# A change to a kernel

A Trainium2 kernel in raw Bass. Each change is traced through the code before it is run; then its result is given, and at the end why.

## The inputs

From the reference program:

~~~python
kernel_name = 'mk_seq_preln_d1_jaxref_r8_fa7e70'
_drawn_inputs = setup_inputs
def setup_inputs(seed: int=0):
    np.random.seed(seed)
    _w = jnp.asarray
    def _L0_attn_setup():
        import jax, jax.numpy as jnp
        import numpy as np
        D = 128
        H = 16
        DH = D // H
        B, N = (4, 128)
        key = jax.random.key(seed)
        k0, k1, k2 = jax.random.split(key, 3)
        x = jax.random.normal(k0, (B, N, D), jnp.float32)
        Wkqv = jax.random.normal(k1, (H, D, 2 * D + DH), jnp.float32) * 0.02
        bkqv = jnp.zeros((H, 2 * D + DH), jnp.float32)
        Wp = jax.random.normal(k2, (D, D), jnp.float32) * 0.02
        bp = jnp.zeros((D,), jnp.float32)
        return {'x': x, 'Wkqv': Wkqv, 'bkqv': bkqv, 'Wp': Wp, 'bp': bp}
    _L0_attn_in = _L0_attn_setup()
    def _L0_ffn_setup():
        import jax, jax.numpy as jnp
        import numpy as np
        B, S, H = (2, 256, 128)
        E_ROUTED = 8
        TOP_K = 2
        I = 256
        key = jax.random.key(seed)
        ks = jax.random.split(key, 9)
        s = 0.02
        return {'x': jax.random.normal(ks[0], (B, S, H), dtype=jnp.float32), 'shared_gate': jax.random.normal(ks[1], (I, H), dtype=jnp.float32) * s, 'shared_up': jax.random.normal(ks[2], (I, H), dtype=jnp.float32) * s, 'shared_down': jax.random.normal(ks[3], (H, I), dtype=jnp.float32) * s, 'gate_w': jax.random.normal(ks[4], (E_ROUTED, H, I), dtype=jnp.float32) * s, 'up_w': jax.random.normal(ks[5], (E_ROUTED, H, I), dtype=jnp.float32) * s, 'down_w': jax.random.normal(ks[6], (E_ROUTED, I, H), dtype=jnp.float32) * s, 'router_w': jax.random.normal(ks[7], (E_ROUTED, H), dtype=jnp.float32) * s, 'routing_bias': jnp.zeros((E_ROUTED,), dtype=jnp.float32)}
    _L0_ffn_in = _L0_ffn_setup()
    _d = {'L0_attn_x': _L0_attn_in['x'], 'L0_attn_Wkqv': _L0_attn_in['Wkqv'], 'L0_attn_bkqv': _L0_attn_in['bkqv'], 'L0_attn_Wp': _L0_attn_in['Wp'], 'L0_attn_bp': _L0_attn_in['bp'], 'L0_ffn_shared_gate': _L0_ffn_in['shared_gate'], 'L0_ffn_shared_up': _L0_ffn_in['shared_up'], 'L0_ffn_shared_down': _L0_ffn_in['shared_down'], 'L0_ffn_gate_w': _L0_ffn_in['gate_w'], 'L0_ffn_up_w': _L0_ffn_in['up_w'], 'L0_ffn_down_w': _L0_ffn_in['down_w'], 'L0_ffn_router_w': _L0_ffn_in['router_w'], 'L0_ffn_routing_bias': _L0_ffn_in['routing_bias']}
    _x0 = _d['L0_attn_x']
    _d['L0_attn_x'] = jax.random.normal(jax.random.fold_in(jax.random.key(seed), 1), (8, 512, 128), dtype=_x0.dtype)
    del _x0
    return _d
def setup_inputs(seed=0):
    import zlib
    import numpy as np
    out = dict(_drawn_inputs(seed))
    spreads = {'L0_attn_bkqv': (0.0, 0.351), 'L0_attn_bp': (0.0, 0.1), 'L0_ffn_routing_bias': (0.0, 0.8)}
    factors = {'L0_attn_Wkqv': 8.0,
     'L0_ffn_shared_gate': 6.671,
     'L0_ffn_shared_up': 6.474,
     'L0_ffn_shared_down': 6.428,
     'L0_ffn_gate_w': 8.0,
     'L0_ffn_up_w': 8.0,
     'L0_ffn_down_w': 8.0,
     'L0_ffn_router_w': 8.0}
    for name, (base, spread) in spreads.items():
        noise = np.random.default_rng([zlib.crc32(name.encode()), seed]).standard_normal(out[name].shape)
        drawn = base * np.exp(spread * noise) if base else spread * noise
        out[name] = jnp.asarray(drawn.astype(out[name].dtype))
    for name, factor in factors.items():
        out[name] = (out[name] * factor).astype(out[name].dtype)
    return out
~~~

## The kernel

This version passes the check below. Parts that the changes do not touch are left out, as marked.

~~~python
import concourse.bass as bass
from concourse import mybir
import numpy as np
from contextlib import ExitStack
F32 = mybir.dt.float32
F32R = mybir.dt.float32r
BF16 = mybir.dt.bfloat16
F16 = mybir.dt.float16
I32 = mybir.dt.int32
ALU = mybir.AluOpType
ACT = mybir.ActivationFunctionType
AX = mybir.AxisListType
P = 128
B, N, D = 8, 512, 128
H, DH = 16, 8
E, I = 8, 256
TB = N // P
TOK = B * N
# ... lines 19 to 24 left out
EW = 2 * I + 2 * D
# ... lines 26 to 29 left out
def f(ap):
    return ap.bitcast(F32)
def seg(i, n, width=None):
    width = n if width is None else width
    return slice(i * n, i * n + width) if isinstance(i, int) else bass.ds(i * n, width)
# ... lines 35 to 38 left out
def positive(value):
    return not isinstance(value, int) or value > 0
# ... lines 41 to 43 left out
def loop(eng, turns, body):
    body(0)
    with eng.Fori(1, turns) as t:
        body(t)
class Chain:
    def __init__(self, eng, sem, turn, per):
        self.eng, self.sem, self.base, self.n, self.per = eng, sem, turn * per, 0, per
    def link(self, ins):
        ins.then_inc(self.sem, 1)
        self.n += 1
        self.eng.wait_ge(self.sem, self.base + self.n)
    def end(self):
        assert self.n == self.per, (self.n, self.per)
def rsqrt_steps(nc, link, v, y, t):
# ... lines 58 to 60 left out
    for _ in range(4):
        link(nc.vector.tensor_tensor(t, y, y, ALU.mult))
        link(nc.vector.tensor_tensor(t, t, v, ALU.mult))
        link(nc.vector.tensor_scalar(t, t, -0.5, 1.5, ALU.mult, ALU.add))
        link(nc.vector.tensor_tensor(y, y, t, ALU.mult))
RSQRT_LINKS = 3 + 4 * 4
class Mem:
    def __init__(self, nc, io):
        (self.x, self.Wkqv, self.bkqv, self.Wp, self.bp, self.shared_gate, self.shared_up, self.shared_down, self.gate_w,
         self.up_w, self.down_w, self.router_w, self.routing_bias, self.out, self.w_dram) = io
# ... lines 71 to 76 stand in the diff
        self.bv_bc = sb("bv_bc", [P, H, DH], F32)
        self.bp_bc = sb("bp_bc", [P, D], F32)
        self.rb_bc = sb("rb_bc", [P, E], F32)
        self.order = sb("order", [P, TILES, E], F32)
        self.x_sb = sb("x_sb", [P, TILES, D], F32)
# ... lines 82 to 87 stand in the diff
        self.ml = sb("ml", [P, H, D], F32R)
        self.bq = sb("bq", [P, H], F32)
        self.wv = sb("wv", [P, H * DH], F32)
        self.wp = sb("wp", [P, D], F32)
        self.rwT = sb("rwT", [P, E], F32)
        self.wraw = sb("wraw", [P, 2, EW], F32)
        self.wh = [sb(f"wh{s}", [P, EW], F32R) for s in range(2)]
        self.wl = [sb(f"wl{s}", [P, EW], F32R) for s in range(2)]
        self.psum = [nc.alloc_psum_tensor(f"bank{i}", [P, 512], F32) for i in range(8)]
        self.o_sb = sb("o_sb", [P, TILES, H * V1], F32)
def prepare(nc, m, ctx):
    sb, sem = tiles(nc, ctx), nc.alloc_semaphore
# ... lines 100 to 125 left out
    dve_chain = sem("dve_chain0")
    with nc.Block() as block:
        @block.sync
        def _(sp):
            sp.dma_start(bias_rows[:, :], m.bkqv).then_inc(small_loaded, 16)
            sp.dma_start(rw_rows[:, :], m.router_w).then_inc(small_loaded, 16)
            sp.dma_start(m.bv_bc[:, :, :], m.bkqv[:, 2 * D:KQV].partition_broadcast(P)).then_inc(small_loaded, 16)
            sp.dma_start(m.bp_bc[:, :], m.bp.partition_broadcast(P)).then_inc(small_loaded, 16)
            sp.dma_start(m.rb_bc[:, :], m.routing_bias.partition_broadcast(P)).then_inc(small_loaded, 16)
            sp.dma_start(m.wp[:, :], m.Wp).then_inc(small_loaded, 16)
            for n in range(H // HG):
                if n >= 2:
                    sp.wait_ge(m_done, (n - 1) * HG)
                    sp.wait_ge(wv_copied, n - 1)
                sp.dma_start(wst[:, n % 2, :, :], m.Wkqv[n * HG:(n + 1) * HG, :, :].rearrange("h d e -> d h e")).then_inc(head_loaded[n % 2], 16)
            sp.wait_ge(small_loaded, 16 * 6)
        @block.scalar
        def _(act):
            with act.Fori(0, B) as b:
                act.dma_start(m.x_sb[:, bass.ds(b * TB, TB), :], m.x[bass.ds(b, 1), :, :].rearrange("b (t p) d -> p (b t) d", p=P)).then_inc(x_loaded, 16)
# ... lines 146 to 150 left out
            nc.scalar.activation(m.rwT[:, :], m.psum[6][:, H:H + E], ACT.Copy).then_inc(bias_copied, 1)
            def turn(t):
                for k in range(4):
                    act.wait_ge(w_T, t * 4 + k + 1)
                    if positive(t * 4 + k - 1):
                        act.wait_ge(m_done, t * 4 + k - 1)
                    nc.scalar.activation(wT[:, k % 2, :], m.psum[k % 2][:, 0:2 * D], ACT.Copy).then_inc(w_copied, 1)
                    act.wait_ge(m_done, t * 4 + k + 1)
                    nc.scalar.activation(m.mh[:, bass.ds(t * 4 + k, 1), :], m.psum[2 + k % 2][:, 0:D], ACT.Copy, scale=SCALE).then_inc(mh_ready, 1)
            loop(act, H // (2 * HG), turn)
            for k in range(2):
                act.wait_ge(shared_T, k + 1)
                nc.scalar.activation(m.wraw[:, 0, k * 512:min(EW, k * 512 + 512)], m.psum[4 + k][:, 0:min(512, EW - k * 512)], ACT.Copy).then_inc(shared_copied, 1)
            act.wait_ge(x_loaded, 16 * B)
# ... lines 165 to 170 stand in the diff
            pool.wait_ge(consts, 3)
            for t in (m.ident, m.ident_b):
                nc.gpsimd.affine_select(out=t[:, :], in_=t[:, :], compare_op=ALU.not_equal, fill=1.0, base=0, pattern=[[-1, P]], channel_multiplier=1).then_inc(ident_made, 1)
            nc.gpsimd.affine_select(out=m.mask_b[:, :], in_=m.mask_b[:, :], compare_op=ALU.is_ge, fill=MASKED, base=0, pattern=[[-1, P]], channel_multiplier=1)
            nc.gpsimd.memset(m.v_sb[:, :, :], 0.0).then_inc(consts, 1)
            pool.wait_ge(consts, 4)
            nc.gpsimd.memset(m.v_sb[:, :, :].rearrange("p t (h c k) -> p (t h) c k", c=V1, k=PARTS)[:, :, DH, 0], 1.0)
            for e in range(E):
                nc.gpsimd.memset(m.order[:, :, e], float(E - e))
            for n in range(H // HG):
                pool.wait_ge(head_loaded[n % 2], n // 2 * 16 + 16)
                nc.gpsimd.tensor_copy(m.wv[:, seg(n, HG * DH)].rearrange("p (h d) -> p h d", h=HG), wst[:, n % 2, :, 2 * D:KQV]).then_inc(wv_copied, 1)
        @block.vector
        def _(dve):
            dve.wait_ge(x_loaded, 16 * B)
            for t in range(TILES):
                nc.vector.bn_stats(bn[:, t, :], m.x_sb[:, t, :]).then_inc(dve_chain, 1)
            for t in range(TILES):
                dve.wait_ge(dve_chain, t + 1)
                last = nc.vector.bn_aggr(m.stats[:, t, :], bn[:, t, :])
            last.then_inc(dve_chain, 1)
            dve.wait_ge(dve_chain, TILES + 1)
# ... lines 193 to 197 left out
            def turn(t):
                for k in range(4):
                    dve.wait_ge(mh_ready, t * 4 + k + 1)
                    ps = m.psum[2 + k % 2]
                    nc.vector.scalar_tensor_tensor(out=m.ml[:, bass.ds(t * 4 + k, 1), :], in0=ps[:, 0:D], scalar=SCALE, in1=f(m.mh[:, bass.ds(t * 4 + k, 1), :]), op0=ALU.mult, op1=ALU.subtract)
                    nc.vector.tensor_scalar(m.bq[:, bass.ds(t * 4 + k, 1)], ps[:, D:D + 1], SCALE, None, ALU.mult).then_inc(ml_ready, 1)
            loop(dve, H // (2 * HG), turn)
        @block.tensor
        def _(pe):
# ... lines 207 to 209 left out
            nc.tensor.transpose(m.psum[6][:, H:H + E], rw_rows[:, :], m.ident[0:E, 0:E]).then_inc(bias_T, 1)
            pe.wait_ge(bias_copied, 1)
            def turn(t):
                for k in range(4):
                    s, j = k // HG, k % HG
                    if j == 0:
                        pe.wait_ge(head_loaded[s], t * 16 + 16)
                    if positive(t * 4 + k - 1):
                        pe.wait_ge(w_copied, t * 4 + k - 1)
                    for c in range(2):
                        last = nc.tensor.transpose(m.psum[k % 2][:, c * D:(c + 1) * D], wst[:, s, j, c * D:(c + 1) * D], m.ident[:, :])
                    last.then_inc(w_T, 1)
                    pe.wait_ge(w_copied, t * 4 + k + 1)
                    if positive(t * 4 + k - 1):
                        pe.wait_ge(ml_ready, t * 4 + k - 1)
                    nc.tensor.matmul(m.psum[2 + k % 2][:, 0:D], wT[:, k % 2, D:2 * D], wT[:, k % 2, 0:D], start=True, stop=True)
                    nc.tensor.matmul(m.psum[2 + k % 2][:, D:D + 1], wT[:, k % 2, 0:D], bqT[:, bass.ds(t * 4 + k, 1)], start=True, stop=True).then_inc(m_done, 1)
            loop(pe, H // (2 * HG), turn)
            pe.wait_ge(shared_loaded, 48)
            for k in range(6):
# ... lines 230 to 232 left out
                last = nc.tensor.transpose(nc_out, src, m.ident[:, :])
                if k in (3, 5):
                    last.then_inc(shared_T, 1)
def first_norm(nc, m, ctx):
    sb, sem = tiles(nc, ctx), nc.alloc_semaphore
    xn = sb("xn", [P, 2, TB, D], F32)
# ... lines 239 to 246 stand in the diff
            def turn(t):
                c = Chain(dve, dve_chain, t, 2 * (2 * PARTS - 1))
                for s in range(2):
                    b = t * 2 + s
                    if positive(b - 1):
                        dve.wait_ge(x_T, b - 1)
                    for i in range(TB):
                        last = nc.vector.tensor_scalar(xn[:, s, i, :], m.x_sb[:, bass.ds(b * TB + i, 1), :], m.stats[:, bass.ds(b * TB + i, 1), 0], m.rstd[:, bass.ds(b * TB + i, 1)], ALU.subtract, ALU.mult)
                    last.then_inc(xn_ready, 1)
                for s in range(2):
                    b = t * 2 + s
                    dve.wait_ge(xst_ready, b + 1)
                    dve.wait_ge(xh_ready, b + 1)
                    nc.vector.tensor_tensor(m.xl[:, seg(b, N)], xst[:, s, :], f(m.xh[:, seg(b, N)]), ALU.subtract).then_inc(xl_ready, 1)
                for s in range(2):
                    b = t * 2 + s
                    dve.wait_ge(v_done, b + 1)
# ... lines 264 to 266 left out
                    for k in range(PARTS - 1):
                        c.link(nc.vector.tensor_copy(parts[:, :, :, :, k], v32[:, :, :, :]))
                        c.link(nc.vector.tensor_tensor(v32[:, :, :, :], v32[:, :, :, :], parts[:, :, :, :, k], ALU.subtract))
                    nc.vector.tensor_copy(parts[:, :, :, :, PARTS - 1], v32[:, :, :, :]).then_inc(v_ready, 1)
                    dve.wait_ge(v_ready, b + 1)
                c.end()
            loop(dve, B // 2, turn)
        @block.gpsimd
        def _(pool):
# ... lines 276 to 281 stand in the diff
                for s in range(2):
                    b = t * 2 + s
                    act.wait_ge(x_T, b + 1)
                    if positive(b - 1):
                        act.wait_ge(v_done, b - 1)
                    if positive(b - 1):
                        act.wait_ge(xl_ready, b - 1)
                    nc.scalar.activation(xst[:, s, :], m.psum[s][:, :], ACT.Copy).then_inc(xst_ready, 1)
                    nc.scalar.activation(m.xh[:, seg(b, N)], m.psum[s][:, :], ACT.Copy).then_inc(xh_ready, 1)
            loop(act, B // 2, turn)
        @block.tensor
        def _(pe):
            def turn(t):
                for s in range(2):
                    b = t * 2 + s
                    pe.wait_ge(xn_ready, b + 1)
                    if positive(b - 1):
                        pe.wait_ge(xh_ready, b - 1)
                    for i in range(TB):
                        last = nc.tensor.transpose(m.psum[s][:, i * P:(i + 1) * P], xn[:, s, i, :], m.ident[:, :])
                    last.then_inc(x_T, 1)
                for s in range(2):
                    b = t * 2 + s
                    pe.wait_ge(xst_ready, b + 1)
                    if positive(b - 1):
                        pe.wait_ge(v_ready, b - 1)
                    for i in range(TB):
# ... lines 309 to 317 stand in the diff
    bst = sb("bst", [P, 2], F32)
    vst = sb("vst", [P, 2, TB, VC], BF16)
    qh = [sb(f"qh{k}", [P, N], F32R) for k in range(2)]
    ql = [sb(f"ql{k}", [P, N], F32R) for k in range(2)]
    nmax = sb("nmax", [P, 3, 2], F32)
    p_sb = [sb(f"p_sb{k}", [P, N], F32) for k in range(3)]
    pTh = [sb(f"pTh{k}", [P, N], F16) for k in range(6)]
# ... lines 325 to 357 left out
        with nc.Fori(3, TURNS, engines=(eng.engine,), hint_back_edge=True) as turn:
# ... lines 359 to 361 left out
    with nc.Block() as block:
        @block.gpsimd
        def _(pool):
# ... lines 365 to 371 left out
            def stage_v(turn, k):
# ... lines 373 to 375 left out
                nc.gpsimd.tensor_copy(vst[:, k, :, :], m.v_sb[:, seg(b, TB), seg(h, VC)]).then_inc(v_staged, 1)
# ... lines 377 to 388 left out
        def _(pe):
# ... lines 390 to 437 left out
        def _(act):
            def emit(stage, u, g, turn, r):
                k, j = r // SH, r % SH
                if stage == "q" and j == 0:
# ... lines 442 to 444 left out
                    nc.scalar.activation(qh[k][:, :], m.psum[Q_BANK][:, :], ACT.Identity, bias=bst[:, k:k + 1]).then_inc(qh_ready, 1)
# ... lines 446 to 453 left out
                if stage == "t":
# ... lines 455 to 458 left out
                    nc.scalar.activation(pTh[r][:, 0:w], m.psum[T_BANK[r % 3]][:, 0:w], ACT.Copy, scale=LIFT).then_inc(pTh_ready, 1)
            run(act, ACT_STAGES, emit)
        @block.vector
        def _(dve):
            def emit(stage, u, g, turn, r):
                k, j = r // SH, r % SH
                if stage == "q" and j == 0:
# ... lines 466 to 468 left out
                    nc.vector.scalar_tensor_tensor(out=ql[k][:, :], in0=m.psum[Q_BANK][:, :], scalar=bst[:, k:k + 1], in1=f(qh[k][:, :]), op0=ALU.add, op1=ALU.subtract).then_inc(ql_ready, 1)
# ... lines 470 to 476 left out
                if stage == "t":
# ... lines 478 to 481 left out
                    nc.vector.scalar_tensor_tensor(out=pTl[r][:, 0:w], in0=m.psum[T_BANK[r % 3]][:, 0:w], scalar=LIFT, in1=pTh[r][:, 0:w], op0=ALU.mult, op1=ALU.subtract).then_inc(pTl_ready, 1)
                if stage == "o" and j == SH - 1:
# ... lines 484 to 486 left out
                    nc.vector.tensor_reduce(out=m.o_sb[:, seg(b, TB), seg(h, V1)], in_=m.psum[O_BANK][:, 0:TB * VC].rearrange("p (t c k) -> p t c k", t=TB, k=PARTS), axis=AX.X, op=ALU.add).then_inc(o_ready, 1)
            run(dve, DVE_STAGES, emit)
def after_attention(nc, m, ctx):
    sb, sem = tiles(nc, ctx), nc.alloc_semaphore
    rinv = sb("rinv", [P, TILES, H], F32)
    on = sb("on", [P, 2, TB, D], F32)
# ... lines 493 to 498 left out
    lg = sb("lg", [P, TILES, E], F32)
    ex = sb("ex", [P, TILES, E], F32)
    pr = sb("pr", [P, TILES, E], F32)
    p2 = sb("p2", [P, TILES, E], F32)
    eq = sb("eq", [P, TILES, E], F32)
    sel = sb("sel", [P, 2, TILES, E], F32)
    top = sb("top", [P, 4, TILES], F32)
# ... lines 506 to 514 stand in the diff
        @block.vector
        def _(dve):
            c = Chain(dve, dve_chain, 0, CHAIN3)
            c.link(nc.vector.reciprocal(rinv[:, :, :], m.o_sb[:, :, :].rearrange("p t (h d) -> p t h d", h=H)[:, :, :, DH]))
            def norm_o(t):
                for s in range(2):
# ... lines 521 to 523 left out
                    nc.vector.tensor_tensor(on[:, s, :, :].rearrange("p t (h d) -> p t h d", h=H), o[:, :, :, 0:DH],
                                            rinv[:, seg(t * 2 + s, TB), :].unsqueeze(3).to_broadcast([P, TB, H, DH]), ALU.mult).then_inc(on_ready, 1)
            def residual(t):
                for s in range(2):
                    dve.wait_ge(proj_done, t * 2 + s + 1)
                    xs = m.x_sb[:, seg(t * 2 + s, TB), :]
                    nc.vector.tensor_tensor(xs, bank(1, s)[:, :].rearrange("p (t d) -> p t d", t=TB), xs, ALU.add).then_inc(x_added, 1)
# ... lines 531 to 535 left out
            for i in range(TILES):
                if i % TB == 0:
                    dve.wait_ge(x_added, i // TB + 1)
                nc.vector.bn_stats(bn[:, i, :], m.x_sb[:, i, :]).then_inc(bn_chain, 1)
            for i in range(TILES):
                dve.wait_ge(bn_chain, i + 1)
# ... lines 542 to 553 left out
            def low_and_logits(t):
                for s in range(2):
                    dve.wait_ge(hst_ready, t * 2 + s + 1)
                    dve.wait_ge(hh_ready, t * 2 + s + 1)
                    nc.vector.tensor_tensor(m.xl[:, seg(t * 2 + s, N)], hst[:, s, :], f(m.xh[:, seg(t * 2 + s, N)]), ALU.subtract).then_inc(hl_ready, 1)
                for s in range(2):
                    dve.wait_ge(logits_done, t * 2 + s + 1)
                    nc.vector.tensor_tensor(lg[:, seg(t * 2 + s, TB), :], bank(2, s)[:, 0:TB * E].rearrange("p (t e) -> p t e", e=E),
                                            m.rb_bc[:, :].unsqueeze(1).to_broadcast([P, TB, E]), ALU.add).then_inc(lg_ready, 1)
# ... lines 563 to 567 left out
            dve.wait_ge(ex_ready, 1)
# ... lines 569 to 588 left out
        def _(pe):
# ... lines 590 to 609 left out
            def turn(t):
                for s in range(2):
                    pe.wait_ge(hn_ready, t * 2 + s + 1)
                    if positive(t * 2 + s - 1):
                        pe.wait_ge(hh_ready, t * 2 + s - 1)
                    else:
                        pe.wait_ge(onT_ready, B)
                    for i in range(TB):
                        last = nc.tensor.transpose(bank(0, s)[:, i * P:(i + 1) * P], hn[:, s, i, :], m.ident[:, :])
                    last.then_inc(h_T, 1)
                for s in range(2):
                    pe.wait_ge(hst_ready, t * 2 + s + 1)
                    if positive(t * 2 + s - 1):
                        pe.wait_ge(lg_ready, t * 2 + s - 1)
                    for i in range(TB):
                        last = nc.tensor.matmul(bank(2, s)[:, i * E:(i + 1) * E], hst[:, s, i * P:(i + 1) * P], m.rwT[:, :], start=True, stop=True)
                    last.then_inc(logits_done, 1)
            loop(pe, B // 2, turn)
            pe.wait_ge(w_ready, 1)
            for g in range(WT_GROUPS):
                nc.tensor.transpose(bank(3, g)[:, 0:P], w_sb[:, seg(g, P // E), :].rearrange("p t e -> p (t e)"), m.ident[:, :]).then_inc(w_T2, 1)
        @block.scalar
        def _(act):
            def copy_o(t):
                for s in range(2):
# ... lines 635 to 637 left out
                    nc.scalar.activation(onT[:, s, :], bank(0, s)[:, :], ACT.Copy).then_inc(onT_ready, 1)
            loop(act, B // 2, copy_o)
            def turn(t):
                for s in range(2):
                    act.wait_ge(h_T, t * 2 + s + 1)
                    if positive(t * 2 + s - 1):
                        act.wait_ge(hl_ready, t * 2 + s - 1)
                    if positive(t * 2 + s - 1):
                        act.wait_ge(logits_done, t * 2 + s - 1)
                    nc.scalar.activation(hst[:, s, :], bank(0, s)[:, :], ACT.Copy).then_inc(hst_ready, 1)
                    nc.scalar.activation(m.xh[:, seg(t * 2 + s, N)], bank(0, s)[:, :], ACT.Copy).then_inc(hh_ready, 1)
            loop(act, B // 2, turn)
            act.wait_ge(lg_ready, B)
            nc.scalar.activation(ex[:, :, :], lg[:, :, :], ACT.Exp, scale=-1.0).then_inc(ex_ready, 1)
# ... lines 652 to 657 stand in the diff
                sp.wait_ge(wT_ready, g + 1)
                sp.dma_start(m.w_dram[g * P:(g + 1) * P, :], wT_sb[:, g, :]).then_inc(w_stored, 16)
            sp.wait_ge(w_stored, 16 * WT_GROUPS)
WT_GROUPS = TILES * E // P
CHAIN3 = 1 + 1 + 1 + RSQRT_LINKS + 2 + 11 + 4
# ... lines 663 to 671 stand in the diff
    yst = sb("yst", [P, 2, N], F32)
    out_sb = sb("out_sb", [P, 2, TB, D], F32)
    w_loaded = [sem(f"w_loaded{s}") for s in range(2)]
# ... lines 675 to 718 stand in the diff
            with sp.Fori(1, E // 2) as q:
                load(q * 2, q * 2 + 1, 1)
                load(q * 2 + 1, q * 2 + 2, 0)
            def turn(t):
                for s in range(2):
                    sp.wait_ge(out_ready, t * 2 + s + 1)
                    sp.dma_start(m.out[bass.ds(t * 2 + s, 1), :, :].rearrange("b (t p) d -> p (b t) d", p=P), out_sb[:, s, :, :]).then_inc(out_stored, 16)
            loop(sp, B // 2, turn)
# ... lines 727 to 772 stand in the diff
                    nc.tensor.matmul(m.psum[YB][:, :], w_h, gul[par][k][:, :], start=False, stop=False)
                    last = nc.tensor.matmul(m.psum[YB][:, :], w_l, guh[par][k][:, :], start=False, stop=(k == 1))
# ... lines 775 to 786 stand in the diff
                        bank = m.psum[banks[k]][:, :]
                        nc.tensor.matmul(bank, w_h, x_h, start=True, stop=False)
                        nc.tensor.matmul(bank, w_h, x_l, start=False, stop=False)
                        last = nc.tensor.matmul(bank, w_l, x_h, start=False, stop=True)
                    last.then_inc(gate_up, 1)
                if isinstance(b, int) and b == 0:
                    if positive(p):
                        down(1 - slot, nb - 1, 1)
                else:
                    down(slot, nb - 1, 1 - par)
            sweep(pe, one)
            down(0, BATCHES - 1, 1)
            def turn(t):
                for s in range(2):
                    pe.wait_ge(yst_ready, t * 2 + s + 1)
                    if positive(t * 2):
                        pe.wait_ge(out_ready, t * 2)
                    for i in range(TB):
                        last = nc.tensor.transpose(m.psum[5 + s][:, i * P:(i + 1) * P], yst[:, s, i * P:(i + 1) * P], m.ident[:, :])
                    last.then_inc(y_T, 1)
            loop(pe, B // 2, turn)
        @block.scalar
        def _(act):
            def one(p, slot, b, par):
                nb = p * B + b
                for k in range(2):
# ... lines 813 to 819 stand in the diff
                    act.wait_ge(gu_ready, n + 1)
# ... lines 821 to 827 stand in the diff
                    if positive(t * 2):
                        act.wait_ge(y_T, t * 2)
                    nc.scalar.activation(yst[:, s, :], y[:, seg(t * 2 + s, N)], ACT.Copy).then_inc(yst_ready, 1)
# ... lines 831 to 868 stand in the diff
                    if positive(t * 32):
                        dve.wait_ge(out_stored, t * 32)
                    nc.vector.tensor_tensor(out_sb[:, s, :, :], m.psum[5 + s][:, :].rearrange("p (t d) -> p t d", t=TB), m.x_sb[:, seg(t * 2 + s, TB), :], ALU.add).then_inc(out_ready, 1)
            loop(dve, B // 2, turn)
def layer(nc, io):
    m = Mem(nc, io)
    for phase in (prepare, first_norm, attention, after_attention, experts):
        with ExitStack() as ctx:
            phase(nc, m, ctx)
_INS = {"L0_attn_x": "x", "L0_attn_Wkqv": "Wkqv", "L0_attn_bkqv": "bkqv", "L0_attn_Wp": "Wp", "L0_attn_bp": "bp",
# ... lines 879 to 895 left out
~~~

## The check

Each version is built for the chip and then run in the instruction-level simulator with its race detector on. The run must end, and the outputs must be finite and agree with the reference within bounds. A version can fail by a data race, a semaphore race, a deadlock, NaN or inf, wrong values, a read of memory that it has not written, or a refusal by the build. The simulator fills memory that was never written with NaN and refuses most reads of bytes that still belong to an earlier tile. The race detector takes semaphore waits and drains, with what follows from them, as order. Queue order serves between TensorE's matmuls and transposes, except in the row-tile case below; on another engine it does not order a compute instruction's write after an earlier compute instruction's read, whatever the distance. It also counts as data races, when nothing orders them, two engines on one PSUM bank and 32-partition quadrant, reads included; two matmuls from different row tiles of one tiling mode into one bank and quadrant; and two Pool instructions in which different Q7 cores both read or both write the same 16 partitions, the cores being counted from each operand's start partition. A wait on an engine's compute instruction covers its earlier compute instructions. Most reads of SBUF or PSUM bytes last written under another tensor's name are refused, padding included.

## Change 1, to the kernel above

~~~diff
--- before.py
+++ after.py
@@ -71,6 +71,7 @@
         sb = nc.alloc_sbuf_tensor
         self.carrier = sb("carrier", [P, 64], F32)
         self.carriers = 0
+        self.one = sb("one", [P, 1], F32)
         self.ident = sb("ident", [P, P], F32)
         self.ident_b = sb("ident_b", [P, P], BF16)
         self.mask_b = sb("mask_b", [P, P], BF16)
@@ -82,6 +83,7 @@
         self.xh = sb("xh", [P, TOK], F32R)
         self.xl = sb("xl", [P, TOK], F32R)
         self.v_sb = sb("v_sb", [P, TILES, H * VC], BF16)
+        self.y = self.v_sb[:, :, :].rearrange("p t c -> p (t c)")[:, 0:2 * TOK].bitcast(F32)
         self.stats = sb("stats", [P, TILES, 2], F32)
         self.rstd = sb("rstd", [P, TILES], F32)
         self.mh = sb("mh", [P, H, D], F32R)
@@ -165,6 +167,7 @@
         @block.gpsimd
         def _(pool):
             nc.gpsimd.memset(m.carrier[:, 0:1], 0.0)
+            nc.gpsimd.memset(m.one[:, :], 1.0)
             nc.gpsimd.memset(m.ident[:, :], 0.0).then_inc(consts, 1)
             nc.gpsimd.memset(m.ident_b[:, :], 0.0).then_inc(consts, 1)
             nc.gpsimd.memset(m.mask_b[:, :], 0.0).then_inc(consts, 1)
@@ -239,8 +242,8 @@
     xst = sb("xst", [P, 2, N], F32)
     v32 = sb("v32", [P, TB, H, DH], F32)
     dve_chain = sem("dve_chain1")
-    xn_ready, x_T, xst_ready, xh_ready, xl_ready, v_done, v_ready, xb_done = (
-        sem(n) for n in ("xn_ready", "x_T", "xst_ready", "xh_ready", "xl_ready", "v_done", "v_ready", "xb_done"))
+    xn_ready, x_T, xst_ready, xh_ready, xl_ready, v_done, v_ready, xb_done, shared_split = (
+        sem(n) for n in ("xn_ready", "x_T", "xst_ready", "xh_ready", "xl_ready", "v_done", "v_ready", "xb_done", "shared_split"))
     with nc.Block() as block:
         @block.vector
         def _(dve):
@@ -276,6 +279,10 @@
             pool.wait_ge(xn_ready, B)
             nc.gpsimd.tensor_tensor(m.x_sb[:, :, :], m.x_sb[:, :, :], m.bp_bc[:, :].unsqueeze(1).to_broadcast([P, TILES, D]), ALU.add).then_inc(xb_done, 1)
             pool.wait_ge(xb_done, 1)
+            nc.gpsimd.tensor_tensor(m.wh[0][:, :], m.wraw[:, 0, :], m.carrier[:, 0:1].to_broadcast([P, EW]), ALU.add).then_inc(shared_split, 1)
+            pool.wait_ge(shared_split, 1)
+            nc.gpsimd.tensor_tensor(m.wl[0][:, :], m.wraw[:, 0, :], f(m.wh[0][:, :]), ALU.subtract).then_inc(shared_split, 1)
+            pool.wait_ge(shared_split, 2)
         @block.scalar
         def _(act):
             def turn(t):
@@ -309,9 +316,9 @@
                         last = nc.tensor.matmul(m.psum[2 + s][:, i * P:(i + 1) * P], xst[:, s, i * P:(i + 1) * P], m.wv[:, :], start=True, stop=True)
                     last.then_inc(v_done, 1)
             loop(pe, B // 2, turn)
-PE_STAGES = (("s", 3), ("t", 5), ("o", 8), ("q", 0))
-ACT_STAGES = (("t", 6), ("q", 1), ("s", 4))
-DVE_STAGES = (("q", 2), ("o", 9), ("t", 7), ("s", 3))
+PE_STAGES = (("s", 3), ("t", 5), ("q", 0), ("o", 8))
+ACT_STAGES = (("q", 1), ("s", 4), ("t", 5))
+DVE_STAGES = (("q", 2), ("o", 9), ("s", 4), ("t", 7))
 def attention(nc, m, ctx):
     sb, sem = tiles(nc, ctx), nc.alloc_semaphore
     mst = sb("mst", [P, 2, 2 * D], F32R)
@@ -506,9 +513,9 @@
     w_sb = sb("w_sb", [P, TILES, E], F32)
     wT_sb = sb("wT_sb", [P, WT_GROUPS, P], F32)
     names = ("on_ready", "on_T", "onT_ready", "proj_done", "x_added", "hn_ready", "h_T", "hst_ready", "hh_ready", "hl_ready",
-             "logits_done", "lg_ready", "ex_ready", "w_ready", "w_T2", "wT_ready", "w_stored", "bn_chain", "dve_chain3")
+             "logits_done", "lg_ready", "ex_ready", "w_ready", "w_T2", "wT_ready", "w_stored", "bn_chain", "dve_chain3", "y_zero")
     (on_ready, on_T, onT_ready, proj_done, x_added, hn_ready, h_T, hst_ready, hh_ready, hl_ready,
-     logits_done, lg_ready, ex_ready, w_ready, w_T2, wT_ready, w_stored, bn_chain, dve_chain) = (sem(n) for n in names)
+     logits_done, lg_ready, ex_ready, w_ready, w_T2, wT_ready, w_stored, bn_chain, dve_chain, y_zero) = (sem(n) for n in names)
     def bank(kind, s):
         return m.psum[kind * 2 + s]
     with nc.Block() as block:
@@ -652,6 +659,10 @@
             for g in range(WT_GROUPS):
                 act.wait_ge(w_T2, g + 1)
                 nc.scalar.activation(wT_sb[:, g, :], bank(3, g)[:, 0:P], ACT.Copy).then_inc(wT_ready, 1)
+        @block.gpsimd
+        def _(pool):
+            nc.gpsimd.memset(m.y, 0.0).then_inc(y_zero, 1)
+            pool.wait_ge(y_zero, 1)
         @block.sync
         def _(sp):
             for g in range(WT_GROUPS):
@@ -663,9 +674,9 @@
 def experts(nc, m, ctx):
     sb, sem = tiles(nc, ctx), nc.alloc_semaphore
     wbc = [sb(f"wbc{s}", [P, TOK], F32) for s in range(2)]
-    y = m.v_sb[:, :, :].rearrange("p t c -> p (t c)")[:, 0:2 * TOK].bitcast(F32)
+    y = m.y
     sg = sb("sg", [P, 2, N], F32)
-    su = sb("su", [P, 2, N], F32)
+    yw = sb("yw", [P, 2, N], F32)
     gu = [sb(f"gu{s}", [P, 2, N], F32) for s in range(2)]
     guh = [[sb(f"guh{s}{k}", [P, N], F32R) for k in range(2)] for s in range(2)]
     gul = [[sb(f"gul{s}{k}", [P, N], F32R) for k in range(2)] for s in range(2)]
@@ -675,44 +686,44 @@
     wbc_loaded = [sem(f"wbc_loaded{s}") for s in range(2)]
     wh_ready = sem("wh_ready")
     w_split = sem("w_split")
-    ones_made = sem("ones_made")
-    y_zero = sem("y_zero")
     gate_up = sem("gate_up")
     silu_ready = sem("silu_ready")
-    su_ready = sem("su_ready")
     gu_ready = sem("gu_ready")
     guh_ready = sem("guh_ready")
-    gul_ready = sem("gul_ready")
+    gul_ready = [sem(f"gul_ready{k}") for k in range(2)]
     down_done = sem("down_done")
+    yw_ready = sem("yw_ready")
     y_added = sem("y_added")
     yst_ready, y_T, out_ready, out_stored = (sem(n) for n in ("yst_ready", "y_T", "out_ready", "out_stored"))
     GB, UB, YB = (0, 1), (2, 3), 4
     BATCHES = (E + 1) * B
     def sweep(eng, one, between=None):
-        def expert(p, slot):
+        def expert(p, slot, last=False):
             for par in range(2):
-                one(p, slot, 0 + par, par)
-            if between:
-                between(p, slot)
+                one(p, slot, par, par)
+            if between and not last:
+                between(p + 1, 1 - slot)
             with eng.Fori(1, B // 2) as j:
                 for par in range(2):
                     one(p, slot, j * 2 + par, par)
         expert(0, 0)
-        with eng.Fori(0, E // 2) as q:
+        with eng.Fori(0, E // 2 - 1) as q:
             expert(q * 2 + 1, 1)
             expert(q * 2 + 2, 0)
+        expert(E - 1, 1)
+        expert(E, 0, last=True)
     with nc.Block() as block:
         @block.sync
         def _(sp):
             def load(e, p, slot):
-                if positive(p - 1):
-                    sp.wait_ge(w_split, p - 1)
+                if positive(p - 2):
+                    sp.wait_ge(w_split, p - 2)
                 ei = slice(e, e + 1) if isinstance(e, int) else bass.ds(e, 1)
                 sp.dma_start(m.wraw[:, slot, 0:I], m.gate_w[ei, :, :].rearrange("e h i -> h (e i)")).then_inc(w_loaded[slot], 16)
                 sp.dma_start(m.wraw[:, slot, I:2 * I], m.up_w[ei, :, :].rearrange("e h i -> h (e i)")).then_inc(w_loaded[slot], 16)
                 sp.dma_start(m.wraw[:, slot, 2 * I:EW].rearrange("p (k d) -> p k d", k=2), m.down_w[ei, :, :].rearrange("e (k p) d -> p (e k) d", p=P)).then_inc(w_loaded[slot], 16)
-                if positive((p - 1) * 2 * B):
-                    sp.wait_ge(gu_ready, (p - 1) * 2 * B)
+                if positive(p - 2):
+                    sp.wait_ge(yw_ready, (p - 1) * B)
                 sp.dma_start(wbc[slot][:, :].rearrange("p (t n) -> p t n", n=P), m.w_dram.rearrange("(t e) n -> e t n", e=E)[ei, :, :].rearrange("e t n -> (e t) n").partition_broadcast(P)).then_inc(wbc_loaded[slot], 16)
             load(0, 1, 1)
             load(1, 2, 0)
@@ -727,46 +738,32 @@
             sp.wait_ge(out_stored, 16 * B)
         @block.gpsimd
         def _(pool):
-            def split(p, slot):
-                if positive(p):
-                    if positive((p - 1) * B):
-                        pool.wait_ge(down_done, (p - 1) * B)
-                    pool.wait_ge(w_loaded[slot], ((p - 1) // 2) * 48 + 48)
-                nc.gpsimd.tensor_tensor(m.wh[slot][:, :], m.wraw[:, slot, :], m.carrier[:, 0:1].to_broadcast([P, EW]), ALU.add).then_inc(wh_ready, 1)
-                pool.wait_ge(wh_ready, p + 1)
-                nc.gpsimd.tensor_tensor(m.wl[slot][:, :], m.wraw[:, slot, :], f(m.wh[slot][:, :]), ALU.subtract).then_inc(w_split, 1)
             def one(p, slot, b, par):
                 nb = p * B + b
-                for k in range(2):
-                    pool.wait_ge(guh_ready, nb * 2 + k + 1)
-                    if positive(nb - 1):
-                        pool.wait_ge(down_done, nb - 1)
-                    nc.gpsimd.tensor_tensor(gul[par][k][:, :], gu[par][:, k, :], f(guh[par][k][:, :]), ALU.subtract).then_inc(gul_ready, 1)
-            nc.gpsimd.memset(wbc[0][:, :], 1.0).then_inc(ones_made, 1)
-            pool.wait_ge(ones_made, 1)
-            nc.gpsimd.memset(y, 0.0).then_inc(y_zero, 1)
-            split(0, 0)
-            def expert(p, slot, last=False):
-                for par in range(2):
-                    one(p, slot, par, par)
-                if not last:
-                    split(p + 1, 1 - slot)
-                with pool.Fori(1, B // 2) as j:
-                    for par in range(2):
-                        one(p, slot, j * 2 + par, par)
-            expert(0, 0)
-            with pool.Fori(0, E // 2 - 1) as q:
-                expert(q * 2 + 1, 1)
-                expert(q * 2 + 2, 0)
-            expert(E - 1, 1)
-            expert(E, 0, last=True)
+                pool.wait_ge(guh_ready, nb * 2 + 2)
+                if positive(nb - 1):
+                    pool.wait_ge(down_done, nb - 1)
+                if positive(nb):
+                    pool.wait_ge(yw_ready, nb)
+                if positive(nb - 1):
+                    pool.wait_ge(y_added, nb - 1)
+                nc.gpsimd.tensor_tensor(gul[par][1][:, :], gu[par][:, 1, :], f(guh[par][1][:, :]), ALU.subtract).then_inc(gul_ready[1], 1)
+                if positive(nb):
+                    before = b - 1 if not isinstance(b, int) or b > 0 else B - 1
+                    ys = y[:, seg(before, N)]
+                    nc.gpsimd.tensor_tensor(ys, ys, yw[:, 1 - par, :], ALU.add).then_inc(y_added, 1)
+            sweep(pool, one)
+            pool.wait_ge(yw_ready, BATCHES)
+            pool.wait_ge(y_added, BATCHES - 1)
+            ys = y[:, seg(B - 1, N)]
+            nc.gpsimd.tensor_tensor(ys, ys, yw[:, 1, :], ALU.add).then_inc(y_added, 1)
         @block.tensor
         def _(pe):
             def down(slot, n_batch, par):
                 if positive(n_batch):
-                    pe.wait_ge(y_added, n_batch)
+                    pe.wait_ge(yw_ready, n_batch)
                 for k in range(2):
-                    pe.wait_ge(gul_ready, n_batch * 2 + k + 1)
+                    pe.wait_ge(gul_ready[k], n_batch + 1)
                     w_h = m.wh[slot][:, 2 * I + k * D:2 * I + (k + 1) * D]
                     w_l = m.wl[slot][:, 2 * I + k * D:2 * I + (k + 1) * D]
                     nc.tensor.matmul(m.psum[YB][:, :], w_h, guh[par][k][:, :], start=(k == 0), stop=False)
@@ -775,12 +772,12 @@
                 last.then_inc(down_done, 1)
             def one(p, slot, b, par):
                 nb = p * B + b
-                if isinstance(b, int) and b == 0:
-                    pe.wait_ge(w_split, p + 1)
+                if isinstance(b, int) and b == 0 and positive(p):
+                    pe.wait_ge(w_split, p)
                 x_h, x_l = m.xh[:, seg(b, N)], m.xl[:, seg(b, N)]
                 for k in range(2):
                     if positive(nb * 2 + k - 1):
-                        pe.wait_ge(su_ready, nb * 2 + k - 1)
+                        pe.wait_ge(gu_ready, nb * 2 + k - 1)
                     for c, banks in ((0, GB), (1, UB)):
                         w_h = m.wh[slot][:, c * I + k * P:c * I + (k + 1) * P]
                         w_l = m.wl[slot][:, c * I + k * P:c * I + (k + 1) * P]
@@ -813,7 +810,7 @@
                     n = nb * 2 + k
                     act.wait_ge(gate_up, n + 1)
                     if positive(n - 1):
-                        act.wait_ge(su_ready, n - 1)
+                        act.wait_ge(gu_ready, n - 1)
                     nc.scalar.activation(sg[:, k, :], m.psum[GB[k]][:, :], ACT.Silu).then_inc(silu_ready, 1)
                 for k in range(2):
                     n = nb * 2 + k
@@ -821,7 +818,12 @@
                     if positive(nb - 1):
                         act.wait_ge(down_done, nb - 1)
                     nc.scalar.activation(guh[par][k][:, :], gu[par][:, k, :], ACT.Copy).then_inc(guh_ready, 1)
-            sweep(act, one)
+            def split_high(p, slot):
+                act.wait_ge(w_loaded[slot], (p - 1) // 2 * 48 + 48)
+                if positive(p - 1):
+                    act.wait_ge(down_done, (p - 1) * B)
+                nc.scalar.activation(m.wh[slot][:, :], m.wraw[:, slot, :], ACT.Copy).then_inc(wh_ready, 1)
+            sweep(act, one, split_high)
             def turn(t):
                 for s in range(2):
                     act.wait_ge(y_added, BATCHES)
@@ -831,38 +833,38 @@
             loop(act, B // 2, turn)
         @block.vector
         def _(dve):
-            def add_y(nb, b):
+            def weigh_y(p, slot, nb, b, par):
                 dve.wait_ge(down_done, nb + 1)
-                if isinstance(nb, int) and nb == 0:
-                    dve.wait_ge(y_zero, 1)
-                ys = y[:, seg(b, N)]
-                nc.vector.tensor_tensor(ys, m.psum[YB][:, :], ys, ALU.add).then_inc(y_added, 1)
+                if isinstance(b, int) and b == 0 and positive(p):
+                    dve.wait_ge(wbc_loaded[slot], ((p - 1) // 2) * 16 + 16)
+                if positive(nb - 1):
+                    dve.wait_ge(y_added, nb - 1)
+                weights = wbc[slot][:, seg(b, N)]
+                if isinstance(p, int) and p == 0:
+                    weights = m.one[:, :].to_broadcast([P, N])
+                nc.vector.tensor_tensor(yw[:, par, :], m.psum[YB][:, :], weights, ALU.mult).then_inc(yw_ready, 1)
             def one(p, slot, b, par):
                 nb = p * B + b
-                if isinstance(b, int) and b == 0:
-                    if isinstance(p, int) and p == 0:
-                        dve.wait_ge(ones_made, 1)
-                    else:
-                        dve.wait_ge(wbc_loaded[slot], ((p - 1) // 2) * 16 + 16)
                 for k in range(2):
                     n = nb * 2 + k
                     dve.wait_ge(silu_ready, n + 1)
-                    if positive(n - 1):
-                        dve.wait_ge(gu_ready, n - 1)
-                    nc.vector.tensor_tensor(su[:, k, :], m.psum[UB[k]][:, :], sg[:, k, :], ALU.mult).then_inc(su_ready, 1)
-                for k in range(2):
-                    n = nb * 2 + k
-                    dve.wait_ge(su_ready, n + 1)
-                    if positive(n - 3):
-                        dve.wait_ge(gul_ready, n - 3)
-                    nc.vector.tensor_tensor(gu[par][:, k, :], su[:, k, :], wbc[slot][:, seg(b, N)], ALU.mult).then_inc(gu_ready, 1)
+                    if positive(nb - 1):
+                        dve.wait_ge(gul_ready[k], nb - 1)
+                    nc.vector.tensor_tensor(gu[par][:, k, :], m.psum[UB[k]][:, :], sg[:, k, :], ALU.mult).then_inc(gu_ready, 1)
+                dve.wait_ge(guh_ready, nb * 2 + 1)
+                if positive(nb - 1):
+                    dve.wait_ge(down_done, nb - 1)
+                nc.vector.tensor_tensor(gul[par][0][:, :], gu[par][:, 0, :], f(guh[par][0][:, :]), ALU.subtract).then_inc(gul_ready[0], 1)
                 if isinstance(b, int) and b == 0:
                     if positive(p):
-                        add_y(nb - 1, B - 1)
+                        weigh_y(p - 1, 1 - slot, nb - 1, B - 1, 1 - par)
                 else:
-                    add_y(nb - 1, b - 1)
-            sweep(dve, one)
-            add_y(BATCHES - 1, B - 1)
+                    weigh_y(p, slot, nb - 1, b - 1, 1 - par)
+            def split_low(p, slot):
+                dve.wait_ge(wh_ready, p)
+                nc.vector.tensor_tensor(m.wl[slot][:, :], m.wraw[:, slot, :], f(m.wh[slot][:, :]), ALU.subtract).then_inc(w_split, 1)
+            sweep(dve, one, split_low)
+            weigh_y(E, 0, BATCHES - 1, B - 1, 1)
             def turn(t):
                 for s in range(2):
                     dve.wait_ge(y_T, t * 2 + s + 1)
~~~

### Trace

1. Inventory, in diff order.
- Mem: adds `one` [P,1] and `m.y`, an fp32 view of the first 8192 bf16 of `v_sb`.
- prepare: Pool memsets `m.one` to 1.0.
- first_norm: new semaphore `shared_split`; Pool now writes `wh[0]` and `wl[0]` from `wraw[:, 0, :]`.
- attention: PE, ACT and DVE stage tables reordered; ACT "t" 6 to 5, DVE "s" 3 to 4.
- after_attention: Pool memsets `m.y`, with semaphore `y_zero`.
- experts: `su` is replaced by `yw`; `ones_made`, `su_ready` go; `gul_ready` becomes two; `yw_ready` is new. `sweep` peels experts 0, E-1 and E. Loads wait on `p - 2`. The split moves to ACT (high) and DVE (low). Routing weights now multiply the down output in `weigh_y`, and Pool accumulates `y`. The memset of `wbc[0]` to 1.0 is removed.

2. New names. `m.one` is written by Pool in prepare, before any phase reads it, and Pool waits on later consts increments (`pool.wait_ge(consts, 4)`), which cover it. `m.y` stays under the name `v_sb`, and 32 * H*VC elements exceed 8192 as the old view already needed. The last `v_sb` readers before it are in attention; the memset is in the following phase's block and ends with `pool.wait_ge(y_zero, 1)`.

3. first_norm split. Does the low part read `wh[0]` too early? `pool.wait_ge(shared_split, 1)` precedes it, and `shared_split` reaches 2 with a wait. The source `wraw[:, 0, :]` was copied by ACT in prepare. Both operands are SBUF, legal for Pool. Writes to `wh[0]` in omitted attention lines cannot be excluded, but none is printed.

4. Attention order. PE "t" and ACT "t" now share offset 5, and DVE "t" is 7; PE "s" 3 feeds ACT and DVE "s" 4. The producers stay no later than consumers: PE "t" at 5 needs ACT "s" at 4, a slot earlier; ACT "s" at 4 needs DVE "s" at 4, and DVE "q", "o" ahead of it need older work. The bank waits are left out; nothing printed forms a cycle.

5. Weight loads. p=1 and p=2 go without waits: `p - 2` is -1 and 0. For p=2 in `wraw` slot 0, the only earlier reader is the first_norm split, finished in an earlier phase. p=3 waits `w_split` 1, the low split of expert 1, which itself waited `wh_ready` 1. A loop trip with q=3 loads p=7 (`w_split` 5) and p=8 (`w_split` 6). The `wbc` load waits `yw_ready` `(p-1)*B`: for p=3 that is 16, covering expert 1's batches 8 to 15. For p=2 there is no wait, which is sound only if expert 0 never reads `wbc[0]`. That is the question for step 8.

6. Splits. `split_high(1, 1)` waits `w_loaded[1]` 48; p=2 waits `w_loaded[0]` 48 and `down_done` 8, so expert 0's uses of slot 0 are over. `split_low` waits `wh_ready` p. PE waits `w_split` p at b=0. For p=8, `down_done` 56 covers expert 6. These hold.

7. Batch pipeline. For nb=2, par 0: DVE waits `gul_ready[k]` 1, so Pool's read of `gu[0]` is past; ACT waits `down_done` 1 before `guh[0]`; DVE waits it before `gul[0][0]`. PE waits `gu_ready` before overwriting the gate and up banks. `down` waits `yw_ready`, so bank 4 has been read by DVE. `yw[par]` is rewritten after `y_added` nb-1, and Pool's add waits `yw_ready` nb and `y_added` nb-1. The last add waits `yw_ready` 72 and `y_added` 71, giving 72 for ACT. No stall: PE's `down` for nb-1 needs only earlier `gul_ready` counts.

8. Who supplies expert 0's weights? `weigh_y` has `if isinstance(p, int) and p == 0: weights = m.one[:, :].to_broadcast([P, N])`, otherwise `wbc[slot][:, seg(b, N)]`. In `expert(0, 0)`, p is the Python int 0: the batch 1 call weighs batch 0, and the Fori trips j=1..3 weigh batches 1 to 6, all with `m.one`. Batch 7 is left for the next expert's b=0 call: `weigh_y(p - 1, 1 - slot, nb - 1, B - 1, 1 - par)`.

9. That next expert is `expert(q * 2 + 1, 1)` inside `with eng.Fori(0, E // 2 - 1) as q`. There p is a register expression, as the file's own `positive` treats any non-int. So `p - 1` is an expression whose run-time value at q=0 is 0 but whose type is not int. The test fails, and the emitted instruction reads `wbc[0][:, 7*N:8*N]`. Was this covered before? Yes: the removed `memset(wbc[0][:, :], 1.0)` with `ones_made` gave such a read the value 1.

10. Does a wait order that read against the write of `wbc[0]`? `load(1, 2, 0)` issues the broadcast DMA into `wbc[0]` at once, incrementing `wbc_loaded[0]`. The wait in `weigh_y` is guarded by `isinstance(b, int) and b == 0`; here b is 7, so it is not emitted. DVE's first wait on `wbc_loaded[0]` comes at expert 2's batch 0. Indirect routes: `wh_ready` 1 comes from ACT after `w_loaded[1]`, a different semaphore for other DMAs issued earlier; `w_loaded[0]` is waited on later and counts other DMAs. The Trainium skill's DMA page says that one queue does not order completions and only the full semaphore increment shows landed data. The DVE read and the DMA write are therefore unordered on every schedule.

11. Values too: if the DMA has landed, shared batch 7's output is multiplied by the routing weights of `load(1, 2, 0)`, routed expert `e` = 1, zero for most tokens, instead of 1. If it has not, the bytes may be unwritten. Later trips (q=1, 2) read `wbc[0]` of experts 2 and 4, whose `wbc_loaded[0]` was waited on at b=0, so they are sound. Experts 7 and 8 are ints greater than 0 and also sound.

12. Weighing. The one finding is the read of `wbc[0]` for shared batch 7 at q=0. The missing order against the DMA exists on every schedule and is met at that instruction; wrong values would show only in the final comparison, and an unwritten read depends on the DMA being slow. The forecast is a data race on `wbc[0]`, with wrong values as the fallback.

Verdict before the run: it fails with a data race (chance of passing: 4 in 100).

### Result

The version failed with a data race.

~~~text
RaceCondition: Single-core race (core 0)
READ(wbc0) without proper synchronization with prior op WRITE(wbc0) that updates wbc_loaded0 to 16, but this READ only waited on wbc_loaded0 >= 0. The prior op is SDMA packets on HWDGE queue of SP (qSPDynamicHW) engines 0,1,2,3,4,5,6,7,8,9,10,11,12,13,14,15 (#23 on engine 0).
Prior Instruction I-3009 :  SP DMACopy out=[dt.float32@wbc0_set:[[4096, 128], [128, 32], [1, 128]]] in=[dt.float32@w_dram_set+128:[[0, 128], [1024, 32], [1, 128]]] queue=qSPDynamicHW mode=Copy oob_is_err=True cce_op=AluOpType.bypass single_packet=False ant_dge_precooked=True  update:S[wbc_loaded0]+=16
Current Instruction I-4789 : DVE TensorTensor wait:S[y_added]>=R[DVE_tmp_4786] out=[dt.float32@yw_set+512:[[1024, 128], [1, 512]]] in=[dt.float32@bank4_set:[[512, 128], [1, 512]], dt.float32@wbc0_set+3584:[[4096, 128], [1, 512]]] op=AluOpType.mult  update:S[yw_ready]++1
~~~

## Trying a fix

Steps 9 and 10 found this: I-4789 reads `wbc0_set+3584` (`seg(7, N)`) for shared batch 7, unordered with I-3009, `load(1, 2, 0)`, which updates `wbc_loaded0` to 16. `p` must be the Python int 1 there, so `sweep` should peel expert 1 and reach `m.one`.

~~~diff
--- before.py
+++ after.py
@@ -708,8 +708,8 @@
                     one(p, slot, j * 2 + par, par)
         expert(0, 0)
-        with eng.Fori(0, E // 2 - 1) as q:
+        expert(1, 1)
+        with eng.Fori(1, E // 2) as q:
+            expert(q * 2, 0)
             expert(q * 2 + 1, 1)
-            expert(q * 2 + 2, 0)
-        expert(E - 1, 1)
         expert(E, 0, last=True)
     with nc.Block() as block:
~~~

With `p` the int 1, `weigh_y(0, 0, 7, 7, 1)` multiplies by `m.one` and `wbc[0]` is first read after `wbc_loaded[0]` reaches 16. The loop covers experts 2 to 7, expert 8 follows, and slots and parities are unchanged. For `p = q * 2`, `(p - 1) // 2` gives 0, 1, 2, as the loads need. The risks are how the loop's new expressions lower and a later fault hidden by the stop; both look small. Chance of passing: 86 in 100.

The patched version passed the check.

The run confirms that the race on `wbc[0]` is gone and that no later fault was hidden behind it; the patched version was not run on a chip. The patch cures the fault: shared batch 7 now takes `m.one`. It adds no wait and gives up no part of the change, since peeling expert 1 replaces peeling expert 7. The test in `weigh_y` still depends on the type of `p`, so it holds only while expert 1 stays outside the loop.

## Why change 1 failed

The deciding rule is the code's own: `isinstance(p, int) and p == 0` is settled while the program is built, so a loop expression whose run-time value is 0 fails it. No wait on `wbc_loaded[0]` comes before that read, and by the Trainium skill's DMA page only the full semaphore increment shows landed data, so nothing orders the read after the DMA. A chip would be harmed too: even landed data gives the routing weights of `load(1, 2, 0)`, routed expert `e` = 1, where 1 belongs (not run).

Before the change `wbc[0]` held ones, each batch was weighed within its own expert, and the reload waited on `gu_ready` 16, which covers shared batches 0 to 7.

The trace in hindsight. Steps 8 to 10 decided it, and they hold. Step 3 rested on unprinted attention lines and step 4 on left-out bank waits. The patched version keeps the same stage tables and the same split in `first_norm`, and its pass bears both out under the check. The wrong values and the unwritten read of step 11 were not shown by any run. The last sentence of step 7 is false in its word "only": PE's `down` for nb-1 also waits `yw_ready` nb-1. That count comes from DVE's weighing of batch nb-2, which needs `down_done` nb-1 and not the `down` that is waiting, so this wait makes no stall.

To carry over. When a builder branch tests `isinstance(p, int) and p == 0`, check every call inside a runtime loop whose argument for `p` can be 0 at run time, such as `p - 1` for work carried one iteration late across the peeled boundary.
